# A change to a kernel

A Trainium2 kernel in Tile for eight cores. Each change is traced through the code before it is run; then its result is given, and at the end why.

## The inputs

From the reference program:

~~~python
kernel_name = 'mk_seq_preln_d1_jaxref_r8_23dd58'
~~~

The reference program's inputs, by name, type and shape, before any split over the cores:

~~~text
L0_attn_hidden: bfloat16 [8, 512, 128]
L0_attn_w_norm_in: bfloat16 [128]
L0_attn_w_in_proj: bfloat16 [128, 1544]
L0_attn_conv_w: bfloat16 [256, 1, 4]
L0_attn_conv_b: bfloat16 [256]
L0_attn_w_dt: bfloat16 [8, 256]
L0_attn_b_dt: bfloat16 [256]
L0_attn_A_log: bfloat16 [8]
L0_attn_D: bfloat16 [8]
L0_attn_w_norm_out: bfloat16 [256]
L0_attn_w_out_proj: bfloat16 [256, 128]
L0_ffn_gate_w: bfloat16 [128, 4]
L0_ffn_gate_b: bfloat16 [4]
L0_ffn_sw1: bfloat16 [2, 128, 512]
L0_ffn_sb1: bfloat16 [2, 512]
L0_ffn_sw2: bfloat16 [2, 512, 128]
L0_ffn_sb2: bfloat16 [2, 128]
L0_ffn_rw1: bfloat16 [4, 128, 512]
L0_ffn_rb1: bfloat16 [4, 512]
L0_ffn_rw2: bfloat16 [4, 512, 128]
L0_ffn_rb2: bfloat16 [4, 128]
~~~

## The kernel

This version passes the check below. Lines that stand in the diff are not repeated here, as marked.

~~~python
import numpy as np
from contextlib import ExitStack
import concourse.bass as bass
import concourse.tile as tile
from concourse import mybir
BF = mybir.dt.bfloat16
F32 = mybir.dt.float32
ACT = mybir.ActivationFunctionType
OP = mybir.AluOpType
AX = mybir.AxisListType
EPS32 = float(np.finfo(np.float32).eps)
LN_EPS = 1e-5
def input_shard_spec():
    return {"L0_attn_hidden": (("core_a", "core_b", "hbm"), None, None)}
def kernel(tc, ins, outs):
    nc = tc.nc
    out = outs[0]
    g = {k.replace("L0_attn_", "").replace("L0_ffn_", ""): v[(slice(None),) * len(v.shape)] for k, v in ins.items()}
    x_d = g["hidden"]
    with ExitStack() as st:
# ... lines 21 to 27 stand in the diff
            return PS.tile([128, n], dtype, tag="bank", name="bank")
        xt = P.tile([128, 2, 2, 128], BF, name="xt")
        w_in = P.tile([128, 1544], BF, name="w_in")
        colb = P.tile([128, 3], BF, name="colb")
        acol = P.tile([128, 2], BF, name="acol")
        cw = P.tile([128, 1024], BF, name="cw")
        w_dt = P.tile([8, 256], BF, name="w_dt")
        rowsP = P.tile([128, 260], BF, name="rowsP")
        db = P.tile([128, 8], BF, name="db")
        vrow = P.tile([26, 128], BF, name="vrow")
        wo_raw = P.tile([128, 2, 128], BF, name="wo_raw")
        gw = P.tile([128, 4], BF, name="gw")
        b2p = P.tile([128, 128], BF, name="b2p")
        w1 = P.tile([128, 6, 512], BF, name="w1")
        w2 = P.tile([128, 6, 4, 128], BF, name="w2")
        ones = P.tile([128, 128], BF, name="ones")
        zeros = P.tile([128, 512], BF, name="zeros")
        one1 = P.tile([128, 1], F32, name="one1")
        nc.vector.memset(ones[:], 1.0)
        nc.vector.memset(zeros[:], 0.0)
        nc.vector.memset(one1[:], 1.0)
        nc.vector.memset(rowsP[:], 0.0)
# ... lines 50 to 62 stand in the diff
        nc.sync.dma_start(out=vrow[0:8, :], in_=g["sb1"].rearrange("n (a p) -> (n a) p", p=128))
        nc.sync.dma_start(out=vrow[8:24, :], in_=g["rb1"].rearrange("n (a p) -> (n a) p", p=128))
        nc.sync.dma_start(out=vrow[24:26, :], in_=g["w_norm_out"].rearrange("(a p) -> a p", p=128))
        nc.sync.dma_start(out=gw[:], in_=g["gate_w"])
        nc.sync.dma_start(out=rowsP[0:1, 256:260], in_=g["gate_b"].rearrange("(o c) -> o c", o=1))
        nc.sync.dma_start(out=b2p[0:4, :], in_=g["rb2"])
        nc.sync.dma_start(out=b2p[4:6, :], in_=g["sb2"])
        nc.sync.dma_start(out=w1[:, 0:2, :], in_=g["sw1"].rearrange("n d f -> d n f"))
        nc.sync.dma_start(out=w2[:, 0:2], in_=g["sw2"].rearrange("n (a p) o -> p n a o", p=128))
        nc.sync.dma_start(out=w1[:, 2:6, :], in_=g["rw1"].rearrange("n d f -> d n f"))
        for e in range(4):
            nc.sync.dma_start(out=w2[:, 2 + e], in_=g["rw2"][e].rearrange("(a p) o -> p a o", p=128))
        order = st.enter_context(ExitStack())
        order.enter_context(tc.manual_schedule(engines={mybir.EngineType.PE, mybir.EngineType.Activation,
                                                        mybir.EngineType.DVE, mybir.EngineType.Pool}))
        dum = P.tile([128, 1], F32, name="dum")
        nc.scalar.activation(out=dum[:], in_=one1[:], func=ACT.Sqrt)
# ... lines 80 to 88 stand in the diff
        T = P.tile([128, 128], BF, name="T")
        nc.gpsimd.affine_select(out=T[:], in_=ones[:], pattern=[[1, 128]], compare_op=OP.is_ge,
                                fill=0.0, base=0, channel_multiplier=-1)
        neg = P.tile([128, 4, 128], BF, name="neg")
        nc.gpsimd.affine_select(out=neg[:], in_=zeros[:].rearrange("p (a b) -> p a b", a=4), pattern=[[0, 4], [1, 128]],
                                compare_op=OP.is_ge, fill=-30000.0, base=0, channel_multiplier=-1)
        hind = P.tile([128, 2, 8], BF, name="hind")
        nc.vector.memset(hind[:], -1.0 / 32)
        nc.gpsimd.affine_select(out=hind[:], in_=hind[:], pattern=[[128, 2], [-32, 8]], compare_op=OP.is_ge,
                                fill=0.0, base=0, channel_multiplier=1)
        nc.gpsimd.affine_select(out=hind[:], in_=hind[:], pattern=[[-128, 2], [32, 8]], compare_op=OP.is_ge,
                                fill=0.0, base=31, channel_multiplier=-1)
        mhalf = P.tile([128, 2], F32, name="mhalf")
        nc.vector.memset(mhalf[:], -0.5)
        econst = P.tile([128, 2], F32, name="econst")
        nc.vector.memset(econst[:], float(np.e))
        thr = P.tile([128, 2, 4, 4], F32, name="thr")
        nc.vector.memset(thr[:], 0.0)
        nc.gpsimd.affine_select(out=thr[:], in_=thr[:], pattern=[[0, 2], [-1, 4], [1, 4]], compare_op=OP.is_ge,
                                fill=-1e-30, base=0, channel_multiplier=0)
        gpad = []
        for hf in range(2):
            t_ = P.tile([128, 2, 128], BF, name=f"gpad{hf}")
            nc.vector.memset(t_[:], 0.0)
            nc.vector.memset(t_[:, :, 4:6], 1.0)
            gpad.append(t_)
        hT = P.tile([128, 515], BF, name="hT")
        nc.vector.memset(hT[:, 0:3], 0.0)
        mv = P.tile([128, 2, 2, 2], F32, name="mv")
        rv = P.tile([128, 2, 2, 2], F32, name="rv")
        rr = P.tile([128, 2, 2, 2], F32, name="rr")
        hn = P.tile([128, 2, 2, 128], BF, name="hn")
        col = P.tile([128, 3], F32, name="col")
        for hf in range(2):
            bss = []
            for q in range(2):
                bs = R.tile([128, 6], F32, name="bs")
                nc.vector.bn_stats(out=bs[:], in_=xt[:, hf, q, :])
                bss.append(bs)
            for q in range(2):
                nc.vector.bn_aggr(out=mv[:, hf, q, :], in_=bss[q][:])
            nc.vector.tensor_scalar(out=rv[:, hf, 0, :], in0=mv[:, hf, :, 1], scalar1=1.0 + EPS32, scalar2=EPS32 * LN_EPS,
                                    op0=OP.mult, op1=OP.add)
            nc.vector.tensor_scalar(out=rv[:, hf, 1, :], in0=mv[:, hf, :, 1], scalar1=LN_EPS, scalar2=None, op0=OP.add)
# ... lines 133 to 163 stand in the diff
        wxk = P.tile([128, 4, 256], BF, name="wxk")
        nc.gpsimd.tensor_tensor(out=wxk[:], in0=w_in[:, 256:512].unsqueeze(1).broadcast_to([128, 4, 256]),
                                in1=cw[:].rearrange("p (c k) -> p k c", k=4), op=OP.mult)
        Aind = P.tile([128, 2, 8], BF, name="Aind")
        nc.vector.tensor_tensor(out=Aind[:], in0=hind[:], in1=acol32[:].unsqueeze(2).broadcast_to([128, 2, 8]), op=OP.mult)
        wbt = bank(BF, 1024)
        for i in range(8):
# ... lines 171 to 177 stand in the diff
        for hf in range(2):
            up = bank()
            for ct in range(2):
                nc.tensor.matmul(up[:, ct * 256:(ct + 1) * 256], lhsT=Wc[:, ct * 128:(ct + 1) * 128],
                                 rhs=hT[:, 3 + hf * 256:259 + hf * 256], start=True, stop=True)
# ... lines 183 to 188 stand in the diff
        qps = []
        for hf in range(2):
            qp = bank()
            qps.append(qp)
            for k in range(4):
                b0 = hf * 64
                nc.tensor.matmul(qp[:, k * 128:(k + 1) * 128], lhsT=WT[b0:b0 + 64, 4 + k, :],
                                 rhs=WT[b0:b0 + 64, k, :], start=True, stop=True)
        def q_evac(hf):
            nc.vector.tensor_copy(out=QT[:].rearrange("p (k two) d -> p two k d", two=2)[:, hf],
                                  in_=qps[hf][:].rearrange("p (a b) -> p a b", a=4))
        def a_head(hf):
            ap_ = bank()
            for q in range(2):
                t = hf * 2 + q
                for ct in range(2):
                    nc.tensor.matmul(ap_[:, q * 8:(q + 1) * 8], lhsT=sp[:, ct, t * 128:(t + 1) * 128], rhs=Aind[:, ct, :],
                                     start=ct == 0, stop=ct == 1)
            nc.vector.tensor_copy(out=a[:, hf * 2:hf * 2 + 2], in_=ap_[:, 0:16].rearrange("p (t h) -> p t h", t=2))
        xs = P.tile([128, 4, 256], BF, name="xs")
        zs = P.tile([128, 2, 2, 256], BF, name="zs")
        V = P.tile([128, 8, 512], BF, name="V")
        Ta = P.tile([128, 4, 8, 128], BF, name="Ta")
        xD = P.tile([128, 4, 256], BF, name="xD")
        hc = P.tile([128, 4, 128], BF, name="hc")
        xpl = P.tile([128, 2, 2, 128], F32, name="xpl")
        E = P.tile([128, 3, 2, 128], BF, name="E")
        K = P.tile([128, 3, 256], BF, name="K")
        xw = P.tile([128, 6, 8, 32], BF, name="xw")
        w6 = P.tile([128, 6, 8], F32, name="w6")
        x2 = P.tile([128, 4, 128], F32, name="x2")
        x2nT = P.tile([128, 512], BF, name="x2nT")
        D8 = P.tile([128, 8, 32], BF, name="D8")
        vcol = P.tile([128, 26], F32, name="vcol")
        wo = P.tile([128, 2, 128], BF, name="wo")
        pairs = [(1, 0), (2, 0), (2, 1), (3, 0), (3, 1), (3, 2)]
        par = {}
        ybank = {}
        def x_mm(hf):
            xp = par["xp"] = bank()
            for q in range(2):
                t = hf * 2 + q
                o = xp[:, q * 256:(q + 1) * 256]
                for k in range(4):
                    nc.tensor.matmul(o, lhsT=hT[:, t * 128 + k:t * 128 + k + 128], rhs=wxk[:, k, :], start=k == 0, stop=False)
                nc.tensor.matmul(o, lhsT=ones[:], rhs=rowsP[:, 0:256], start=False, stop=True)
        def x_silu(hf):
            xp = par["xp"]
            th = R.tile([128, 512], F32, name="th")
# ... lines 238 to 245 stand in the diff
                nc.tensor.matmul(zp[:, ct * 256:(ct + 1) * 256], lhsT=w_in[:, ct * 128:(ct + 1) * 128],
                                 rhs=hT[:, 3 + hf * 256:259 + hf * 256], start=True, stop=True)
        def z_silu(hf):
            zp = par["zp"]
            th = R.tile([128, 512], F32, name="th")
            nc.scalar.activation(out=th[:], in_=zp[:], func=ACT.Tanh, scale=0.5)
            nc.vector.scalar_tensor_tensor(out=zs[:, hf].rearrange("p a b -> p (a b)"), in0=th[:],
                                           scalar=1.0, in1=zp[:], op0=OP.add, op1=OP.mult)
        def v_mm(hf, k):
            vp = par[f"v{k}"] = bank()
            for j in range(2):
                nc.tensor.matmul(vp[:, j * 256:(j + 1) * 256], lhsT=QT[:, 2 * k + j, :],
                                 rhs=hT[:, 3 + hf * 256:259 + hf * 256], start=True, stop=True)
        def v_evac(hf, k, act):
            dst = V[:, 2 * k:2 * k + 2, hf * 256:(hf + 1) * 256]
            src = par[f"v{k}"][:].rearrange("p (a b) -> p a b", a=2)
            if act:
                nc.scalar.copy(out=dst, in_=src)
            else:
                nc.vector.tensor_copy(out=dst, in_=src)
        def decay(c):
            for g4 in range(2):
                nc.gpsimd.affine_select(out=Ta[:, c, g4 * 4:g4 * 4 + 4],
                                        in_=a[:, c, g4 * 4:g4 * 4 + 4].unsqueeze(2).broadcast_to([128, 4, 128]),
                                        pattern=[[0, 4], [1, 128]], compare_op=OP.is_ge, fill=0.0, base=0,
                                        channel_multiplier=-1)
        def inter_w(cs):
            ks = [k for k, pr in enumerate(pairs) if pr[0] in cs]
            n = len(ks)
            wp = bank()
            for i, k in enumerate(ks):
                c, cp = pairs[k]
                o = wp[:, i * 8:(i + 1) * 8]
                nc.tensor.matmul(o, lhsT=U[:], rhs=a[:, cp, :], start=True, stop=cp + 1 == c)
                for m in range(cp + 1, c):
                    nc.tensor.matmul(o, lhsT=ones[:], rhs=a[:, m, :], start=False, stop=m == c - 1)
# ... lines 282 to 294 stand in the diff
        def x_w(k):
            nc.gpsimd.tensor_tensor(out=xw[:, k], in0=xs[:, pairs[k][1], :].rearrange("p (h d) -> p h d", h=8),
                                    in1=w6[:, k, :].unsqueeze(2).broadcast_to([128, 8, 32]), op=OP.mult)
        def k_state(c):
            kp = bank()
            kk = [k for k, pr in enumerate(pairs) if pr[0] == c]
            for k in kk:
                nc.tensor.matmul(kp[:, 0:256], lhsT=hc[:, pairs[k][1], :], rhs=xw[:, k].rearrange("p a b -> p (a b)"),
                                 start=k == kk[0], stop=k == kk[-1])
            nc.scalar.copy(out=K[:, c - 1, :], in_=kp[:, 0:256])
        def yreg(c, ct, j=None):
# ... lines 306 to 325 stand in the diff
                h = g4 * 4 + j
                nc.tensor.matmul(yreg(c, g4, j), lhsT=xs[:, c, h * 32:h * 32 + 32], rhs=par[f"MG{i}"][:, j * 128:(j + 1) * 128],
                                 start=False, stop=False, skip_group_check=True, tile_position=(0, 32 * j))
        def d_mm(c):
            if c % 2 == 0:
                ybank[c // 2] = PY.tile([128, 512], F32, name=f"y{c // 2}")
            for ct in range(2):
                nc.tensor.matmul(yreg(c, ct), lhsT=xD[:, c, ct * 128:(ct + 1) * 128], rhs=ident[:],
                                 start=c % 2 == 0 and ct == 0, stop=False, skip_group_check=True)
        def inter(c):
            ip = bank()
            for ct in range(2):
                for j in range(4):
                    h = ct * 4 + j
                    nc.tensor.matmul(ip[32 * j:32 * j + 32, ct * 128:(ct + 1) * 128],
                                     lhsT=K[:, c - 1, h * 32:h * 32 + 32],
                                     rhs=V[:, h, c * 128:(c + 1) * 128], start=True, stop=True)
            it = par[f"it{c}"] = R.tile([128, 256], BF, name="it")
            nc.vector.tensor_tensor(out=it[:], in0=ip[:, 0:256], in1=E[:, c - 1].rearrange("p a b -> p (a b)"), op=OP.mult)
        def inter_add(c):
            for ct in range(2):
                nc.tensor.matmul(yreg(c, ct), lhsT=ident[:], rhs=par[f"it{c}"][:, ct * 128:(ct + 1) * 128],
                                 start=False, stop=True, skip_group_check=True)
        def gated(hf):
            yg = par[f"yg{hf}"] = P.tile([128, 2, 256], BF, name=f"yg{hf}")
            nc.vector.tensor_tensor(out=yg[:].rearrange("p a b -> p (a b)"), in0=ybank[hf][:],
                                    in1=zs[:, hf].rearrange("p a b -> p (a b)"), op=OP.mult)
            ysq = par[f"ysq{hf}"] = P.tile([128, 2, 256], BF, name=f"ysq{hf}")
            nc.vector.tensor_tensor(out=ysq[:], in0=yg[:], in1=yg[:], op=OP.mult)
        def post_a(hf):
            pp = par["pp"] = bank()
            ygv = par[f"yg{hf}"][:].rearrange("p c (t q) -> p c q t", q=2)
            ysv = par[f"ysq{hf}"][:].rearrange("p c (t q) -> p c q t", q=2)
            for q in range(2):
                for ct in range(2):
                    nc.tensor.matmul(pp[:, 256 + q:257 + q], lhsT=ysv[:, ct, q, :], rhs=ones[:, 0:1],
                                     start=ct == 0, stop=ct == 1)
            for q in range(2):
                for ct in range(2):
                    nc.tensor.matmul(pp[:, q * 128:(q + 1) * 128], lhsT=ygv[:, ct, q, :], rhs=wo[:, ct, :],
                                     start=ct == 0, stop=ct == 1)
            sv = R.tile([128, 2], F32, name="sv")
            nc.vector.tensor_scalar(out=sv[:], in0=pp[:, 256:258], scalar1=1.0 / 256, scalar2=16 * EPS32,
                                    op0=OP.mult, op1=OP.add)
            ro = par["ro"] = R.tile([128, 2], F32, name="ro")
            nc.gpsimd.tensor_tensor(out=ro[:], in0=sv[:], in1=mhalf[:], op=OP.pow)
        def post_b(hf):
            pp, ro = par["pp"], par["ro"]
            mv2 = par["mv2"] = R.tile([128, 2, 2], F32, name="mv2")
            for q in range(2):
                t = hf * 2 + q
                nc.vector.scalar_tensor_tensor(out=x2[:, t, :], in0=pp[:, q * 128:(q + 1) * 128], scalar=ro[:, q:q + 1],
                                               in1=xpl[:, hf, q, :], op0=OP.mult, op1=OP.add)
            bss = []
            for q in range(2):
                bs = R.tile([128, 6], F32, name="bs")
                nc.vector.bn_stats(out=bs[:], in_=x2[:, hf * 2 + q, :])
                bss.append(bs)
            for q in range(2):
                nc.vector.bn_aggr(out=mv2[:, q, :], in_=bss[q][:])
            v2 = R.tile([128, 2], F32, name="v2")
            nc.vector.tensor_scalar(out=v2[:], in0=mv2[:, :, 1], scalar1=LN_EPS, scalar2=None, op0=OP.add)
            r2 = par["r2"] = R.tile([128, 2], F32, name="r2")
            nc.gpsimd.tensor_tensor(out=r2[:], in0=v2[:], in1=mhalf[:], op=OP.pow)
        def post_c(hf):
            mv2, r2 = par["mv2"], par["r2"]
            tp = bank(BF, 1024)
            for q in range(2):
                t = hf * 2 + q
                xn = R.tile([128, 128], BF, name="xn")
                nc.vector.tensor_scalar(out=xn[:], in0=x2[:, t, :], scalar1=mv2[:, q, 0:1], scalar2=r2[:, q:q + 1],
                                        op0=OP.subtract, op1=OP.mult)
                nc.tensor.transpose(tp[:, q * 128:(q + 1) * 128], xn[:], ident[:])
            nc.scalar.copy(out=x2nT[:, hf * 256:(hf + 1) * 256], in_=tp[:, 0:256])
        def gates_a(hf):
            lp = bank()
            for q in range(2):
                t = hf * 2 + q
                nc.tensor.matmul(lp[:, q * 4:q * 4 + 4], lhsT=x2nT[:, t * 128:(t + 1) * 128], rhs=gw[:], start=True, stop=False)
                nc.tensor.matmul(lp[:, q * 4:q * 4 + 4], lhsT=ones[:], rhs=rowsP[:, 256:260], start=False, stop=True)
            L = R.tile([128, 2, 4], F32, name="L")
            nc.vector.tensor_copy(out=L[:], in_=lp[:, 0:8].rearrange("p (t e) -> p t e", t=2))
            mx = R.tile([128, 2], F32, name="mx")
            nc.vector.tensor_reduce(out=mx[:], in_=L[:], axis=AX.X, op=OP.max)
            Ls = R.tile([128, 2, 4], F32, name="Ls")
            nc.vector.tensor_tensor(out=Ls[:], in0=L[:], in1=mx[:].unsqueeze(2).broadcast_to([128, 2, 4]), op=OP.subtract)
            ex = R.tile([128, 2, 4], F32, name="ex")
            nc.scalar.activation(out=ex[:], in_=Ls[:], func=ACT.Exp)
            df = R.tile([128, 2, 4, 4], F32, name="df")
            nc.vector.tensor_tensor(out=df[:], in0=L[:].unsqueeze(2).broadcast_to([128, 2, 4, 4]),
                                    in1=L[:].unsqueeze(3).broadcast_to([128, 2, 4, 4]), op=OP.subtract)
            nc.vector.tensor_tensor(out=df[:], in0=df[:], in1=thr[:], op=OP.is_gt)
            rank = R.tile([128, 2, 4], F32, name="rank")
            nc.vector.tensor_reduce(out=rank[:], in_=df[:], axis=AX.X, op=OP.add)
            par["g"] = rank, ex
        def gates_b(hf):
            rank, ex = par["g"]
            sm = R.tile([128, 2], F32, name="sm")
            nc.vector.tensor_reduce(out=sm[:], in_=ex[:], axis=AX.X, op=OP.add)
            gt = R.tile([128, 2, 4], F32, name="gt")
            nc.vector.scalar_tensor_tensor(out=gt[:].rearrange("p a b -> p (a b)"), in0=rank[:].rearrange("p a b -> p (a b)"),
                                           scalar=1.5, in1=ex[:].rearrange("p a b -> p (a b)"), op0=OP.is_lt, op1=OP.mult)
            rs = R.tile([128, 2], F32, name="rs")
            nc.vector.reciprocal(out=rs[:], in_=sm[:])
# ... lines 430 to 441 stand in the diff
                hp = bank()
                for f in (2 * f2, 2 * f2 + 1):
                    o = hp[:, (f % 2) * 256:(f % 2 + 1) * 256]
                    nc.tensor.matmul(o, lhsT=w1[:, e, f * 128:(f + 1) * 128], rhs=x2nT[:, hf * 256:(hf + 1) * 256],
                                     start=True, stop=True)
# ... lines 447 to 453 stand in the diff
        accs = [P.tile([128, 2, 128], F32, name=f"acc{hf}") for hf in range(2)]
        obs = [P.tile([128, 2, 128], BF, name=f"ob{hf}") for hf in range(2)]
        def l2(e, hf):
            acc, ob = accs[hf], obs[hf]
            o = bank()
            for q in range(2):
                sl = slice(q * 128, (q + 1) * 128)
                terms = [(par[f"rh{e}{hf}"][:, f, sl], w2[:, e, f, :]) for f in range(4)]
                if e == 1:
                    terms = ([(par[f"rh0{hf}"][:, f, sl], w2[:, 0, f, :]) for f in range(4)] + terms
                             + [(par[f"gT{hf}"][:, sl], b2p[:])])
# ... lines 465 to 478 stand in the diff
            with tc.collective(replica_groups=[list(range(8))], shared_outs=[every[:]], sems=1) as cc:
                (recv,) = cc.sems
                inc = cc.remote_dma_broadcast_einops(every[:], obs[hf][:].rearrange("p a b -> p (a b)"), remote_sem=recv,
# ... lines 482 to 612 stand in the diff
~~~

## The check

Each version is built for the chip and then run in the instruction-level simulator with its race detector on. The run must end, and the outputs must be finite and agree with the reference within bounds. A version can fail by a data race, a semaphore race, a deadlock, NaN or inf, wrong values, a read of memory that it has not written, or a refusal by the build. The simulator fills memory that was never written with NaN and refuses most reads of bytes that still belong to an earlier tile. Tile gives a tile its slot at its first write; tiles of one tag take their slots in the order in which the code first writes them, while other ready work may be reordered; a deadlock over slots is found when the kernel is built.

## Change 1, to the kernel above

~~~diff
--- before.py
+++ after.py
@@ -21,7 +21,7 @@
         st.enter_context(nc.allow_low_precision(reason="bf16 operands, fp32 accumulation"))
         st.enter_context(nc.allow_non_contiguous_dma(reason="small parameter loads"))
         P = st.enter_context(tc.sbuf_pool(name="sb", bufs=1))
-        R = st.enter_context(tc.sbuf_pool(name="rot", bufs=4))
+        R = st.enter_context(tc.sbuf_pool(name="rot", bufs=6))
         PS = st.enter_context(tc.psum_pool(name="ps", bufs=6))
         PY = st.enter_context(tc.psum_pool(name="py", bufs=1))
         def bank(dtype=F32, n=512):
@@ -50,13 +50,14 @@
         nc.vector.memset(b2p[:], 0.0)
         nc.sync.dma_start(out=xt[:], in_=x_d[0].rearrange("(h p q) d -> p h q d", h=2, q=2))
         nc.scalar.dma_start(out=colb[:, 0:1], in_=g["w_norm_in"].rearrange("(a p) -> p a", p=128))
-        nc.sync.dma_start(out=w_in[:], in_=g["w_in_proj"])
+        nc.sync.dma_start(out=w_in[:, 1536:1544], in_=g["w_in_proj"][:, 1536:1544])
+        nc.scalar.dma_start(out=w_dt[:], in_=g["w_dt"])
+        nc.sync.dma_start(out=w_in[:, 0:1536], in_=g["w_in_proj"][:, 0:1536])
         nc.scalar.dma_start(out=cw[:], in_=g["conv_w"].rearrange("c o k -> (c o k)").partition_broadcast(128))
         nc.sync.dma_start(out=colb[:, 1:3], in_=g["b_dt"].rearrange("(a p) -> p a", p=128))
         for ct in range(2):
             nc.sync.dma_start(out=acol[:, ct:ct + 1],
                               in_=g["A_log"][ct * 4:ct * 4 + 4].unsqueeze(1).broadcast_to([4, 32]).unsqueeze(2))
-        nc.sync.dma_start(out=w_dt[:], in_=g["w_dt"])
         nc.sync.dma_start(out=rowsP[0:1, 0:256], in_=g["conv_b"].rearrange("(o c) -> o c", o=1))
         nc.sync.dma_start(out=db[:], in_=g["D"].partition_broadcast(128))
         nc.sync.dma_start(out=wo_raw[:], in_=g["w_out_proj"].rearrange("(a p) d -> p a d", p=128))
@@ -80,9 +81,11 @@
         ident = P.tile([128, 128], BF, name="ident")
         nc.gpsimd.affine_select(out=ident[:], in_=ones[:], pattern=[[-1, 128]], compare_op=OP.is_equal,
                                 fill=0.0, base=0, channel_multiplier=1)
-        wu = bank()
-        for i in range(8):
-            nc.tensor.matmul(wu[:], lhsT=zeros[:, 0:128], rhs=zeros[:], start=True, stop=True)
+        def warm(n, cols=512):
+            wu = bank()
+            for _ in range(n):
+                nc.tensor.matmul(wu[:, 0:cols], lhsT=zeros[:, 0:128], rhs=zeros[:, 0:cols], start=True, stop=True)
+        warm(8)
         U = P.tile([128, 128], BF, name="U")
         nc.gpsimd.affine_select(out=U[:], in_=ones[:], pattern=[[-1, 128]], compare_op=OP.is_gt,
                                 fill=0.0, base=0, channel_multiplier=1)
@@ -133,31 +136,32 @@
             nc.scalar.activation(out=rr[:, hf], in_=rv[:, hf], func=ACT.Sqrt)
         dum2 = P.tile([128, 1], F32, name="dum2")
         nc.scalar.activation(out=dum2[:], in_=one1[:], func=ACT.Softplus)
-        hps = []
-        for hf in range(2):
+        tps = bank(BF, 1024)
+        nc.tensor.transpose(tps[0:8, 0:128], w_in[:, 1536:1544], ident[:])
+        wdT = P.tile([8, 128], BF, name="wdT")
+        hps = [bank(BF, 1024) for _ in range(2)]
+        def hn_half(hf):
             nc.vector.reciprocal(out=rr[:, hf], in_=rr[:, hf])
-            hp_ = bank(BF, 1024)
-            hps.append(hp_)
             for q in range(2):
                 nc.vector.tensor_scalar(out=hn[:, hf, q, :], in0=xt[:, hf, q, :], scalar1=mv[:, hf, q, 0:1],
                                         scalar2=rr[:, hf, 0, q:q + 1], op0=OP.subtract, op1=OP.mult)
-                nc.tensor.transpose(hp_[:, q * 128:(q + 1) * 128], hn[:, hf, q, :], ident[:])
-        nc.vector.tensor_copy(out=col[:, 0:1], in_=colb[:, 0:1])
+                nc.tensor.transpose(hps[hf][:, q * 128:(q + 1) * 128], hn[:, hf, q, :], ident[:])
         def hT_evac(hf):
             nc.vector.tensor_scalar(out=hT[:, 3 + hf * 256:259 + hf * 256].rearrange("d (p q) -> d q p", q=2),
                                     in0=hps[hf][:, 0:256].rearrange("d (q p) -> d q p", q=2), scalar1=col[:, 0:1],
                                     scalar2=None, op0=OP.mult)
-        hT_evac(0)
-        tps = bank(BF, 1024)
-        nc.tensor.transpose(tps[0:8, 0:128], w_in[:, 1536:1544], ident[:])
-        wdT = P.tile([8, 128], BF, name="wdT")
+        hn_half(0)
         nc.vector.tensor_copy(out=wdT[:], in_=tps[0:8, 0:128])
-        hT_evac(1)
         wcp = bank()
         nc.tensor.matmul(wcp[:, 0:256], lhsT=wdT[:], rhs=w_dt[:], start=True, stop=True)
         Wc = P.tile([128, 256], BF, name="Wc")
+        warm(1)
+        hn_half(1)
+        nc.vector.tensor_copy(out=col[:, 0:1], in_=colb[:, 0:1])
         nc.vector.tensor_copy(out=Wc[:], in_=wcp[:, 0:256])
+        hT_evac(0)
         nc.vector.tensor_copy(out=col[:, 1:3], in_=colb[:, 1:3])
+        hT_evac(1)
         acol32 = P.tile([128, 2], F32, name="acol32")
         nc.gpsimd.tensor_copy(out=acol32[:], in_=acol[:])
         nc.gpsimd.tensor_tensor(out=acol32[:], in0=econst[:], in1=acol32[:], op=OP.pow)
@@ -171,7 +175,7 @@
             nc.tensor.transpose(wbt[:, i * 128:(i + 1) * 128], w_in[:, 512 + i * 128:640 + i * 128], ident[:])
         WT = P.tile([128, 8, 128], BF, name="WT")
         wv = wbt[:].rearrange("p (a b) -> p a b", a=8)
-        nc.scalar.copy(out=WT[:, 0:4], in_=wv[:, 0:4])
+        nc.vector.tensor_copy(out=WT[:, 0:4], in_=wv[:, 0:4])
         nc.vector.tensor_copy(out=WT[:, 4:8], in_=wv[:, 4:8])
         sp = P.tile([128, 2, 512], BF, name="sp")
         a = P.tile([128, 4, 8], BF, name="a")
@@ -183,6 +187,7 @@
             for ct in range(2):
                 nc.scalar.activation(out=sp[:, ct, hf * 256:(hf + 1) * 256], in_=up[:, ct * 256:(ct + 1) * 256],
                                      func=ACT.Softplus, bias=col[:, 1 + ct:2 + ct], scale=1.0)
+            warm(1)
         dum3 = P.tile([128, 1], F32, name="dum3")
         nc.scalar.activation(out=dum3[:], in_=one1[:], func=ACT.Exp)
         QT = P.tile([128, 8, 128], BF, name="QT")
@@ -238,8 +243,9 @@
             nc.scalar.activation(out=th[:], in_=xp[:], func=ACT.Tanh, scale=0.5)
             nc.vector.scalar_tensor_tensor(out=xs[:, hf * 2:hf * 2 + 2, :].rearrange("p a b -> p (a b)"), in0=th[:],
                                            scalar=1.0, in1=xp[:], op0=OP.add, op1=OP.mult)
-        def x_D(t):
-            nc.gpsimd.tensor_tensor(out=xD[:, t, :], in0=xs[:, t, :], in1=D8[:].rearrange("p h d -> p (h d)"), op=OP.mult)
+        def x_D(hf):
+            nc.vector.tensor_tensor(out=xD[:, hf * 2:hf * 2 + 2, :], in0=xs[:, hf * 2:hf * 2 + 2, :],
+                                    in1=D8[:].rearrange("p h d -> p (h d)").unsqueeze(1).broadcast_to([128, 2, 256]), op=OP.mult)
         def z_mm(hf):
             zp = par["zp"] = bank()
             for ct in range(2):
@@ -269,6 +275,9 @@
                                         in_=a[:, c, g4 * 4:g4 * 4 + 4].unsqueeze(2).broadcast_to([128, 4, 128]),
                                         pattern=[[0, 4], [1, 128]], compare_op=OP.is_ge, fill=0.0, base=0,
                                         channel_multiplier=-1)
+        abc = P.tile([128, 3, 8, 32], BF, name="abc")
+        def a_bc(c0, m):
+            nc.vector.tensor_copy(out=abc[:, c0 - 1:c0 - 1 + m], in_=a[:, c0:c0 + m, :].unsqueeze(3).broadcast_to([128, m, 8, 32]))
         def inter_w(cs):
             ks = [k for k, pr in enumerate(pairs) if pr[0] in cs]
             n = len(ks)
@@ -282,13 +291,11 @@
             nc.scalar.activation(out=w6[:, ks[0]:ks[0] + n, :], in_=wp[:, 0:n * 8].rearrange("p (a b) -> p a b", a=n),
                                  func=ACT.Exp)
             c0, m = cs[0], len(cs)
-            abc = R.tile([128, 2, 8, 32], BF, name="abc")
-            nc.vector.tensor_copy(out=abc[:, 0:m], in_=a[:, c0:c0 + m, :].unsqueeze(3).broadcast_to([128, m, 8, 32]))
             ep = bank()
             for c in cs:
                 for ct in range(2):
                     nc.tensor.matmul(ep[:, ((c - c0) * 2 + ct) * 128:((c - c0) * 2 + ct + 1) * 128],
-                                     lhsT=abc[:, c - c0, ct * 4:ct * 4 + 4, :].rearrange("p a b -> p (a b)"), rhs=T[:],
+                                     lhsT=abc[:, c - 1, ct * 4:ct * 4 + 4, :].rearrange("p a b -> p (a b)"), rhs=T[:],
                                      start=True, stop=True)
             nc.scalar.activation(out=E[:, c0 - 1:c0 - 1 + m].rearrange("p a b c -> p (a b c)"), in_=ep[:, 0:m * 256],
                                  func=ACT.Exp)
@@ -306,20 +313,23 @@
             o = (ct * 2 + c % 2) * 128
             y = ybank[c // 2]
             return y[:, o:o + 128] if j is None else y[32 * j:32 * j + 32, o:o + 128]
-        def grp(i):
+        def diff(i):
             c, g4 = divmod(i, 2)
-            mp = bank()
+            mp = par[f"mp{i}"] = bank()
             nc.tensor.matmul(mp[:], lhsT=ident[:], rhs=neg[:].rearrange("p a b -> p (a b)"), start=True, stop=False)
             nc.tensor.matmul(mp[:], lhsT=U[:], rhs=Ta[:, c, g4 * 4:g4 * 4 + 4, :].rearrange("p a b -> p (a b)"),
                              start=False, stop=True)
-            M = R.tile([128, 512], BF, name="M")
-            nc.scalar.activation(out=M[:], in_=mp[:], func=ACT.Exp)
-            gp = bank()
+        def m_exp(i):
+            M = par[f"M{i}"] = R.tile([128, 512], BF, name="M")
+            nc.scalar.activation(out=M[:], in_=par[f"mp{i}"][:], func=ACT.Exp)
+        def g_mm(i):
+            c, g4 = divmod(i, 2)
+            gp = par[f"gp{i}"] = bank()
             nc.tensor.matmul(gp[:].rearrange("p (a b) -> p a b", a=4), lhsT=hT[:, 3 + c * 128:131 + c * 128],
                              rhs=V[:, g4 * 4:g4 * 4 + 4, c * 128:(c + 1) * 128], start=True, stop=True)
-            MG = R.tile([128, 512], BF, name="MG")
-            nc.vector.tensor_tensor(out=MG[:], in0=gp[:], in1=M[:], op=OP.mult)
-            par[f"MG{i}"] = MG
+        def m_g(i):
+            MG = par[f"MG{i}"] = R.tile([128, 512], BF, name="MG")
+            nc.vector.tensor_tensor(out=MG[:], in0=par[f"gp{i}"][:], in1=par[f"M{i}"][:], op=OP.mult)
         def y_mm(i):
             c, g4 = divmod(i, 2)
             for j in range(4):
@@ -430,12 +440,14 @@
             gts = P.tile([128, 2, 4], F32, name=f"gts{hf}")
             nc.vector.tensor_tensor(out=gts[:], in0=gt[:], in1=rs[:].unsqueeze(2).broadcast_to([128, 2, 4]), op=OP.mult)
             nc.vector.tensor_scalar(out=gpad[hf][:, :, 0:4], in0=gts[:], scalar1=2.0, scalar2=None, op0=OP.mult)
+            par[f"gts{hf}"] = gts
+        def gate_t(hf):
             gtp = bank(BF, 1024)
             for q in range(2):
                 nc.tensor.transpose(gtp[:, q * 128:(q + 1) * 128], gpad[hf][:, q, :], ident[:])
             gT = P.tile([128, 256], BF, name=f"gT{hf}")
             nc.scalar.copy(out=gT[:], in_=gtp[:, 0:256])
-            par[f"gts{hf}"], par[f"gT{hf}"] = gts, gT
+            par[f"gT{hf}"] = gT
         def l1(e, hf):
             rh = par[f"rh{e}{hf}"] = R.tile([128, 4, 256], BF, name="rh")
             for f2 in range(2):
@@ -447,7 +459,7 @@
                 for f in (2 * f2, 2 * f2 + 1):
                     o = hp[:, (f % 2) * 256:(f % 2 + 1) * 256]
                     b = vcol[:, e * 4 + f:e * 4 + f + 1]
-                    if f == 3 or (f == 1 and hf and e % 2):
+                    if f == 3 or (f == 1 and hf and e < 2):
                         nc.vector.tensor_scalar(out=rh[:, f, :], in0=o, scalar1=b, scalar2=0.0, op0=OP.add, op1=OP.max)
                     else:
                         nc.scalar.activation(out=rh[:, f, :], in_=o, func=ACT.Relu, bias=b, scale=1.0)
@@ -465,14 +477,13 @@
                 for i, (l, r) in enumerate(terms):
                     nc.tensor.matmul(o[:, sl], lhsT=l, rhs=r, start=i == 0, stop=i == len(terms) - 1)
             if e == 1:
-                nc.vector.scalar_tensor_tensor(out=acc[:].rearrange("p a b -> p (a b)"), in0=o[:, 0:256], scalar=0.5,
-                                               in1=x2[:, hf * 2:hf * 2 + 2].rearrange("p a b -> p (a b)"),
-                                               op0=OP.mult, op1=OP.add)
+                nc.vector.scalar_tensor_tensor(out=ob[:].rearrange("p a b -> p (a b)"), in0=o[:, 0:256], scalar=0.5,
+                                               in1=acc[:].rearrange("p a b -> p (a b)"), op0=OP.mult, op1=OP.add)
             else:
                 for q in range(2):
-                    dst = acc if e < 5 else ob
-                    nc.vector.scalar_tensor_tensor(out=dst[:, q, :], in0=o[:, q * 128:(q + 1) * 128],
-                                                   scalar=par[f"gts{hf}"][:, q, e - 2:e - 1], in1=acc[:, q, :],
+                    base = x2[:, hf * 2 + q, :] if e == 2 else acc[:, q, :]
+                    nc.vector.scalar_tensor_tensor(out=acc[:, q, :], in0=o[:, q * 128:(q + 1) * 128],
+                                                   scalar=par[f"gts{hf}"][:, q, e - 2:e - 1], in1=base,
                                                    op0=OP.mult, op1=OP.add)
         def send(hf):
             every = P.tile([128, 8, 256], BF, name=f"every{hf}")
@@ -482,131 +493,163 @@
                                                      repeat="R p f -> S p R f")
                 cc.wait_inc(recv, inc, acquire=[every[:]])
             nc.sync.dma_start(out=out[:, hf * 256:(hf + 1) * 256, :].rearrange("r (p q) d -> p r (q d)", q=2), in_=every[:])
-        def x_resid(hf):
-            for q in range(2):
-                tmp = R.tile([128, 128], F32, name="xtmp")
-                nc.vector.tensor_scalar(out=tmp[:], in0=xt[:, hf, q, :], scalar1=mv[:, hf, q, 0:1],
-                                        scalar2=rr[:, hf, 1, q:q + 1], op0=OP.subtract, op1=OP.mult)
-                nc.gpsimd.tensor_tensor(out=xpl[:, hf, q, :], in0=tmp[:], in1=xt[:, hf, q, :], op=OP.add)
+        def x_resid(hf, q):
+            tmp = R.tile([128, 128], F32, name="xtmp")
+            nc.gpsimd.tensor_scalar(out=tmp[:], in0=xt[:, hf, q, :], scalar1=mv[:, hf, q, 0:1],
+                                    scalar2=rr[:, hf, 1, q:q + 1], op0=OP.subtract, op1=OP.mult)
+            nc.gpsimd.tensor_tensor(out=xpl[:, hf, q, :], in0=tmp[:], in1=xt[:, hf, q, :], op=OP.add)
+        def hc_tr():
+            hcp = par["hcp"] = bank(BF, 1024)
+            for t in range(4):
+                nc.tensor.transpose(hcp[:, t * 128:(t + 1) * 128], hT[:, 3 + t * 128:131 + t * 128], ident[:])
+        def late_cols():
+            vps = bank(BF, 1024)
+            nc.tensor.transpose(vps[:, 0:26], vrow[:], ident[0:26, 0:26])
+            nc.vector.tensor_copy(out=vcol[:], in_=vps[:, 0:26])
+            for i in range(2):
+                nc.vector.tensor_scalar(out=wo[:, i, :], in0=wo_raw[:, i, :], scalar1=vcol[:, 24 + i:25 + i], scalar2=None,
+                                        op0=OP.mult)
+        warm(2)
+        a_head(0)
         q_evac(0)
+        decay(0)
         x_mm(0)
-        a_head(0)
-        decay(0)
+        a_head(1)
         q_evac(1)
+        a_bc(1, 1)
         nc.gpsimd.tensor_copy(out=D8[:], in_=db[:].unsqueeze(2).broadcast_to([128, 8, 32]))
+        diff(0)
         v_mm(0, 0)
         v_mm(0, 1)
+        x_silu(0)
+        decay(1)
+        m_exp(0)
         v_evac(0, 0, False)
-        x_silu(0)
         v_evac(0, 1, True)
-        a_head(1)
-        x_D(0)
-        grp(0)
+        diff(1)
+        g_mm(0)
         v_mm(0, 2)
         v_mm(0, 3)
+        m_exp(1)
+        m_g(0)
+        x_D(0)
+        a_bc(2, 2)
+        inter_w([1])
+        x_w(0)
         v_evac(0, 2, True)
         v_evac(0, 3, False)
         d_mm(0)
         y_mm(0)
-        decay(1)
-        grp(1)
-        inter_w([1])
-        x_w(0)
-        x_D(1)
-        hcp = bank(BF, 1024)
-        for t in range(4):
-            nc.tensor.transpose(hcp[:, t * 128:(t + 1) * 128], hT[:, 3 + t * 128:131 + t * 128], ident[:])
-        nc.scalar.copy(out=hc[:], in_=hcp[:, 0:512].rearrange("p (a b) -> p a b", a=4))
+        g_mm(1)
+        diff(2)
+        hc_tr()
+        m_g(1)
+        m_exp(2)
+        nc.scalar.copy(out=hc[:], in_=par["hcp"][:, 0:512].rearrange("p (a b) -> p a b", a=4))
+        g_mm(2)
+        diff(3)
         z_mm(0)
         y_mm(1)
-        grp(2)
+        m_g(2)
+        m_exp(3)
+        decay(2)
+        g_mm(3)
+        k_state(1)
+        m_g(3)
+        z_silu(0)
         x_mm(1)
-        z_silu(0)
-        grp(3)
         d_mm(1)
         y_mm(2)
-        decay(2)
-        k_state(1)
+        inter(1)
         x_silu(1)
-        vps = bank(BF, 1024)
-        nc.tensor.transpose(vps[:, 0:26], vrow[:], ident[0:26, 0:26])
-        nc.vector.tensor_copy(out=vcol[:], in_=vps[:, 0:26])
-        for i in range(2):
-            nc.vector.tensor_scalar(out=wo[:, i, :], in0=wo_raw[:, i, :], scalar1=vcol[:, 24 + i:25 + i], scalar2=None,
-                                    op0=OP.mult)
-        inter(1)
+        inter_w([2, 3])
+        v_mm(1, 0)
+        v_mm(1, 1)
         y_mm(3)
         inter_add(1)
         gated(0)
-        inter_w([2, 3])
+        v_evac(1, 0, True)
+        v_evac(1, 1, True)
+        late_cols()
         x_w(1)
         x_w(2)
-        x_D(2)
-        x_resid(0)
-        v_mm(1, 0)
-        v_mm(1, 1)
-        v_evac(1, 0, True)
-        v_evac(1, 1, False)
+        x_resid(0, 0)
+        x_resid(0, 1)
+        diff(4)
         v_mm(1, 2)
         v_mm(1, 3)
+        m_exp(4)
         post_a(0)
+        g_mm(4)
         v_evac(1, 2, True)
-        v_evac(1, 3, True)
-        grp(4)
+        v_evac(1, 3, False)
+        diff(5)
+        m_g(4)
+        x_D(1)
+        decay(3)
+        m_exp(5)
+        g_mm(5)
+        d_mm(2)
+        k_state(2)
+        y_mm(4)
+        m_g(5)
+        post_b(0)
         z_mm(1)
-        d_mm(2)
-        grp(5)
-        decay(3)
-        y_mm(4)
-        k_state(2)
-        post_b(0)
+        diff(6)
+        m_exp(6)
         x_w(3)
         x_w(4)
         x_w(5)
-        x_D(3)
+        inter(2)
+        g_mm(6)
+        y_mm(5)
+        m_g(6)
+        diff(7)
+        m_exp(7)
+        g_mm(7)
+        post_c(0)
+        inter_add(2)
+        d_mm(3)
         z_silu(1)
-        inter(2)
-        y_mm(5)
-        grp(6)
-        inter_add(2)
-        post_c(0)
-        grp(7)
-        d_mm(3)
+        m_g(7)
+        y_mm(6)
         k_state(3)
-        y_mm(6)
         gates_a(0)
         inter(3)
         y_mm(7)
         inter_add(3)
         gated(1)
-        x_resid(1)
-        l1(0, 0)
+        x_resid(1, 0)
+        x_resid(1, 1)
+        l1(2, 0)
         gates_b(0)
+        l1(3, 0)
         post_a(1)
-        l1(1, 0)
-        l2(1, 0)
-        l1(2, 0)
+        l2(2, 0)
+        l1(4, 0)
         post_b(1)
-        l1(3, 0)
-        l2(2, 0)
-        post_c(1)
-        l1(4, 0)
         l2(3, 0)
-        gates_a(1)
         l1(5, 0)
         l2(4, 0)
+        l1(0, 0)
+        post_c(1)
+        l2(5, 0)
+        l1(1, 0)
+        gates_a(1)
+        l1(2, 1)
+        gate_t(0)
+        l2(1, 0)
         gates_b(1)
-        l1(0, 1)
-        l2(5, 0)
         send(0)
-        l1(1, 1)
-        l2(1, 1)
-        l1(2, 1)
         l1(3, 1)
         l2(2, 1)
         l1(4, 1)
         l2(3, 1)
         l1(5, 1)
         l2(4, 1)
+        l1(0, 1)
         l2(5, 1)
+        l1(1, 1)
+        gate_t(1)
+        l2(1, 1)
         send(1)
~~~

### Trace

1. Hunks in order:
- Pool `rot` goes from 4 to 6 slots per tag.
- The `w_in` load is split into columns 1536:1544 and 0:1536; `w_dt` moves to the scalar queue.
- `warm(n)` takes one "bank" tile per call and is called in five places.
- The prologue is reordered: `tps` first, both `hps` created early, `hn_half` and `hT_evac` interleaved with `wdT`, `wcp`, `col`, `Wc`.
- The first half of `WT` is evacuated on DVE.
- `x_D` handles a half at a time on DVE.
- `abc` becomes a persistent tile [128,3,8,32] filled by `a_bc`.
- `grp` splits into `diff`, `m_exp`, `g_mm`, `m_g`.
- `gate_t` leaves `gates_b`.
- One bias/relu step of `l1` changes engine.
- `l2` starts its sum at e=2 and ends at e=1.
- `x_resid` goes to Pool; `hc_tr` and `late_cols` become functions; the main order is rewritten.

2. Does the split load leave bytes of `w_in` unwritten? 0:1536 and 1536:1544 cover all 1544 columns. The `tps` transpose reads 1536:1544, and `wxk` and the `wbt` transposes read inside 0:1536. `w_dt` is still loaded whole, before `wcp`. The tracker orders each reader on its own load.

3. Prologue order. `hps[1]` is created before `wcp` but first written after it. A slot comes at first write, so the sequence is warm, tps, hps0, wcp, warm, hps1: six banks. The seventh, `wbt`, can have the first warm bank, which nobody reads. On DVE: `hn_half(0)`, `wdT`, `hn_half(1)`, `col[:, 0:1]`, `Wc`, `hT_evac(0)`, `col[:, 1:3]`, `hT_evac(1)`. `hT_evac` needs `col[:, 0:1]`, written two instructions earlier. `Wc` needs `wcp`, which needs `wdT`, also earlier. Softplus reads `col[:, 1:3]` later in the code. No edge points forward.

4. The four engines run in code order, so a slot deadlock needs more than six banks open at one point of the code. After the prologue: up0, warm, up1, warm, each `up` closed by its Softplus; then qps0, qps1, warm, `ap_`. At `v_mm(0, 1)` xp, mp0, v0, v1 are open: four. At `v_mm(0, 3)` mp1, gp0, v2, v3: four. `inter_w([1])` runs after `m_exp(1)` and `m_g(0)`, with v2, v3, wp and ep: four at most.

5. Middle: `g_mm(1)`, `diff(2)`, `hc_tr()` open three, closed by `m_g(1)`, `m_exp(2)` and the `hc` copy. Then gp2, mp3, zp; then zp, gp3, kp. After `z_silu(0)`: xp and ip, both closed before `inter_w([2, 3])`. Around `post_a(0)`: v2, v3, pp, mp4, with mp4 closed by `m_exp(4)` and gp4 added. pp stays open over mp5, gp5, kp: four at most.

6. The longest holder is zp of `z_mm(1)`. Before `z_silu(1)` come mp6, ip, gp6, mp7, gp7 and the `tp` of `post_c(0)`: six later tiles. Would a strict rotation hand `tp` the slot of zp? Slots come from a free pool, and by then mp6, ip, gp6 and mp7 have had their last readers in the code. Open there are zp, gp7, tp, so a free bank exists and no cycle forms. The tail opens one or two at a time.

7. Pool `rot`. "M" lives from `m_exp` to `m_g`, at most two; "MG" from `m_g` to `y_mm`, at most two (MG2 and MG3). For "rh": `l1(0, 0)`, `l1(1, 0)`, `l1(2, 1)` precede `l2(1, 0)`, so three are held; earlier rh2 and rh3 or similar pairs. Six slots suffice. The large tags th, rh, M, MG, it, xn, xtmp total roughly 7.5 KB, so two more slots add about 15 KB per partition beside persistent tiles whose large members are 8 KB each; this is small growth.

8. Sources of the split group. `diff(i)` reads `Ta[:, i//2]`: `decay(0)` precedes diff 0, `decay(1)` precedes diff 2, `decay(2)` precedes diff 4, `decay(3)` precedes diff 6. `decay(1)` reads `a[:, 1]` from `a_head(0)`; decay 2 and 3 read `a_head(1)`. `g_mm(0)` reads V heads 0:4, evacuated by k=0,1; `g_mm(1)` comes after k=2,3. `g_mm(4)` follows `v_evac(1, 0)` and `v_evac(1, 1)`; `g_mm(5)` follows `v_evac(1, 3)`. `par["v{k}"]` is rebound by `v_mm(1, k)` only after its first evacuation.

9. `abc` indices: `a_bc(1, 1)` fills slot 0 from `a[:, 1]`; `a_bc(2, 2)` fills slots 1:3 from `a[:, 2:4]`. The matmul uses `abc[:, c - 1, ...]`: c=1 reads 0, c=2 and 3 read 1 and 2. Both fills precede `inter_w([1])` and `inter_w([2, 3])`.

10. The y banks. The Trainium skill's PSUM page says `first_mm` clears the bits of the whole bank in the quadrants written, and later matmuls overwrite where clear. `d_mm(0)` alone starts bank y0 (ct=0); y_mm 0 and 1, `d_mm(1)`, y_mm 2 and 3, `inter_add(1)` follow. For y1: `d_mm(2)`, y_mm 4 and 5, `inter_add(2)`, `d_mm(3)`, y_mm 6 and 7, `inter_add(3)`. `d_mm(3)` carries no start, so c=2 keeps its sum while the clear c=3 columns are overwritten. `x_D(0)` and `x_D(1)` precede `d_mm(0)` and `d_mm(2)`; D8 is written before both.

11. State path: `x_w(0)` follows `inter_w([1])`, and `hc` precedes `k_state(1)`, which precedes `inter(1)`. x_w 1 and 2 precede `k_state(2)`, then `inter(2)`. x_w 3 to 5 precede `k_state(3)`, then `inter(3)`. `late_cols()` writes `wo` and `vcol` before `post_a(0)` and every `l1`.

12. Does the new expert order change the value? At e=2 `base` is `x2`, at e=3,4,5 it is `acc`, and e=1 writes `ob` = 0.5·o + acc. Before, 0.5·o + x2 came first and e=5 wrote `ob`; the sum has the same terms. `rh0`, `gT` and `gts` exist first: `l1(0, hf)`, `gate_t(hf)` and `gates_b(hf)` precede their readers, half 1 included (`gates_b(1)` before `l2(2, 1)`). `par["g"]`, `mv2`, `r2`, `pp`, `ro` are each consumed before being rebound. `ob` is whole before `send`.

13. Operands. `x_resid` on Pool reads only SBUF: xt, mv, rr, with both pointer scalars F32; the skill's GPSIMD page bars only PSUM here. `x_D` on DVE has two SBUF inputs, both starting at partition 0, so the quadrant warning does not apply. `m_g` and `l2` each take one PSUM input. The `WT` copy reads PSUM and writes SBUF. `xpl` is complete before each `post_b`.

14. Weighing: no read precedes its writer and no bank or slot count exceeds six. The riskiest new access is `post_c(0)` taking a bank while zp is open, closed by `m_exp(6)`, `m_g(6)` and `m_exp(7)` ahead of it. Unseen parts of `l1` and builder limits on the Pool `tensor_scalar` leave a little doubt. The forecast is a pass.

Verdict before the run: it passes the check (chance of passing: 87 in 100).

### Result

The version passed the check.

## Why change 1 passed

A near version was refused by the build:

~~~text
AssertionError: matmul: the stationary operand (lhsT) lowers to [[32, 128], [1, 4], [0, 32]], which must be a [K, M] pattern with exactly one free dimension (got 3 dims including the partition dim); slice or rearrange lhsT so its free dims merge (the compiler back end: "RHS AP can only have one free dimension")
~~~

From that version to this one:

~~~diff
--- before.py
+++ after.py
@@ -276,4 +276,7 @@
                                         pattern=[[0, 4], [1, 128]], compare_op=OP.is_ge, fill=0.0, base=0,
                                         channel_multiplier=-1)
+        abc = P.tile([128, 3, 8, 32], BF, name="abc")
+        def a_bc(c0, m):
+            nc.vector.tensor_copy(out=abc[:, c0 - 1:c0 - 1 + m], in_=a[:, c0:c0 + m, :].unsqueeze(3).broadcast_to([128, m, 8, 32]))
         def inter_w(cs):
             ks = [k for k, pr in enumerate(pairs) if pr[0] in cs]
@@ -293,5 +296,5 @@
                 for ct in range(2):
                     nc.tensor.matmul(ep[:, ((c - c0) * 2 + ct) * 128:((c - c0) * 2 + ct + 1) * 128],
-                                     lhsT=a[:, c, ct * 4:ct * 4 + 4].unsqueeze(2).broadcast_to([128, 4, 32]), rhs=T[:],
+                                     lhsT=abc[:, c - 1, ct * 4:ct * 4 + 4, :].rearrange("p a b -> p (a b)"), rhs=T[:],
                                      start=True, stop=True)
             nc.scalar.activation(out=E[:, c0 - 1:c0 - 1 + m].rearrange("p a b c -> p (a b c)"), in_=ep[:, 0:m * 256],
@@ -514,4 +517,5 @@
         a_head(1)
         q_evac(1)
+        a_bc(1, 1)
         nc.gpsimd.tensor_copy(out=D8[:], in_=db[:].unsqueeze(2).broadcast_to([128, 8, 32]))
         diff(0)
@@ -530,4 +534,5 @@
         m_g(0)
         x_D(0)
+        a_bc(2, 2)
         inter_w([1])
         x_w(0)
~~~

The easiest place to break was the stationary operand of the `ep` matmul in `inter_w`. It must hold each head's `a` value repeated over 32 columns.

The near version passed that repetition as a broadcast view, `a[:, c, ct * 4:ct * 4 + 4].unsqueeze(2).broadcast_to([128, 4, 32])`. The message prints it as `[[32, 128], [1, 4], [0, 32]]`. The free steps 1 and 0 cannot merge, so two free dimensions remain and the build stops. The rule comes from the message: lhsT needs a [K, M] pattern with exactly one free dimension.

Here `a_bc` does the broadcast as a DVE copy into real bytes of `abc`. The operand `abc[:, c - 1, ct * 4:ct * 4 + 4, :].rearrange("p a b -> p (a b)")` then has free dims of 4 by step 32 and 32 by step 1, which merge into 128 elements of step 1.

The bytes exist in time. `a_bc(1, 1)` fills slot 0 and `a_bc(2, 2)` fills slots 1 and 2, both after `a_head(1)` and before `inter_w([1])`; index `c - 1` matches.

The earlier kernel was protected the same way, by its own copy into a rotating `abc` inside `inter_w`. How either version behaves on a chip is not run.

The trace in hindsight. The forecast was right. Step 9 came nearest: its fills and `c - 1` indices are correct, but neither it nor step 13 asked whether the lhsT merges to one free dimension, the rule behind the near version's refusal. Step 14 named the bank of `post_c(0)` as riskiest instead.

Step 1 is false twice. "it is called in five places": four call lines make five calls. "one bias/relu step of `l1` changes engine": for f = 1 and hf = 1 the old test selects e = 1, 3, 5 and the new one e = 0, 1, so three steps change.

Step 7's space judgement rested on a partial sum. The pass settles that doubt, and step 14's over the Pool `tensor_scalar`, for the build and simulator only. Step 14's "Unseen parts of `l1`" is false: the kernel listing and the diff hunks together print all of `l1`.

To carry over. When a change alters where a matmul's lhsT comes from, write out its [step, count] pairs and check that the free dims merge into one. A step-0 broadcast beside a step-1 dim does not merge, so here the repeated values are first copied out, before the matmul that reads them as its lhsT.
